# A change to a kernel

A Trainium2 kernel in raw Bass. Each change is traced through the code before it is run; then its result is given, and at the end why.

## The inputs

The reference program's inputs, by name, type and shape:

~~~text
x: float32 [32, 128, 128]
fside_Bx8_0: float32 [32, 8]
condB_sharedgateprob: float32 [32]
itok_B_0_15: int32 [32]
itok_B_0_63: int32 [32]
itok_B_0_2: int32 [32]
L0_cond_Wg: float32 [8, 128, 512]
L0_cond_Wu: float32 [8, 128, 512]
L0_cond_Wd: float32 [8, 512, 128]
L0_cond_Sg: float32 [128, 512]
L0_cond_Su: float32 [128, 512]
L0_cond_Sd: float32 [512, 128]
L1_cond_fc1_w: float32 [512, 128]
L1_cond_fc1_b: float32 [512]
L1_cond_fc2_w: float32 [96, 512]
L1_cond_fc2_b: float32 [96]
L1_cond_experts_w: float32 [16, 32, 512]
L1_cond_experts_b: float32 [16, 32]
L2_cond_W: float32 [64, 128, 128]
L2_cond_b: float32 [64, 128]
L3_cond_Wi0: float32 [5, 128, 512]
L3_cond_Wi1: float32 [5, 128, 512]
L3_cond_Wo: float32 [5, 512, 128]
L3_cond_sWi0: float32 [128, 512]
L3_cond_sWi1: float32 [128, 512]
L3_cond_sWo: float32 [512, 128]
L3_cond_g0: float32 [256, 128]
L3_cond_g1: float32 [128, 2]
~~~

## The kernel

This version passes the check below. Parts that the changes do not touch are left out, as marked.

~~~python
from contextlib import ExitStack
import concourse.bass as bass
from concourse import mybir
F32 = mybir.dt.float32
F32R = mybir.dt.float32r
# ... lines 6 to 12 stand in the diff
GT = GB * P
NG = B // GB
NPAIR = NG // 2
FC = 4
F = FC * P
NE = 8
ROUNDS = NE + 1
E1 = 16
PART = 32
SHARED = P - PART
E2 = 64
# ... lines 24 to 29 stand in the diff
EXP_STEP = 4 * F
RBUF = RING_AT + 2 * FC * 2 * GT
def reach(eng, sem, value):
    if isinstance(value, int) and value <= 0:
        return
    eng.wait_ge(sem, value)
def build_kernel(nc, x, fside, sgate, idx1, idx2, idx3, Wg, Wu, Wd, Sg, Su, Sd,
                 fc1_w, fc1_b, fc2_w, fc2_b, ex_w, ex_b, W2, b2,
                 Wi0, Wi1, Wo, sWi0, sWi1, sWo, g0, g1, out):
    with ExitStack() as ctx:
# ... lines 40 to 43 left out
        def sem(name):
            return ctx.enter_context(nc.semaphore(name))
        psG = [bank("psG0"), bank("psG1")]
        psU = [bank("psU0"), bank("psU1")]
        psY = [bank("psY0"), bank("psY1")]
        psX = [bank("psX0"), bank("psX1")]
        xT = sb("xT", [P, B * P])
        xhi = sb("xhi", [P, B * P], F32R)
        xlo = sb("xlo", [P, B * P], F32R)
        rbuf = sb("rbuf", [P, RBUF], F32R)
        raw = sb("raw", [P, 2, WSET])
        act = sb("act", [P, 2, GT])
        hid = sb("hid", [P, 4, GT])
        h1 = sb("h1", [P, 2, FC, GT])
        ident = sb("ident", [P, P])
        gates = sb("gates", [P, ROUNDS * B])
        fs = sb("fs", [P, B * NE])
        omg = sb("omg", [P, B])
        fc1hi = sb("fc1hi", [P, F], F32R)
        fc1lo = sb("fc1lo", [P, F], F32R)
        fc1T = sb("fc1T", [P, F])
        fc1b = sb("fc1b", [P, FC])
        exT = sb("exT", [P, E1, FC, PART])
        w2 = sb("w2", [P, 2, GB, FC, P])
        bias1 = sb("bias1", [P, B])
        bias2 = sb("bias2", [P, B])
        idxs = sb("idxs", [1, 3, B], I32)
        hot = sb("hot", [E2, 2, B])
        wcat = sb("wcat", [P, 2, GB, P])
# ... lines 73 to 77 left out
        idxb = sb("idxb", [E2, 2, B], I32)
        idxf = sb("idxf", [E2, 2, B])
        row_id = sb("row_id", [E2, 1], I32)
        row_f = sb("row_f", [E2, 1])
        table1 = sb("table1", [E1, P])
        table2 = sb("table2", [E2, P])
        e0r = sb("e0r", [2 * GB, P])
        g1s = sb("g1s", [P, 2])
# ... lines 86 to 96 left out
        xtok = h1f.rearrange("p (b d) -> p b d", b=B)
# ... lines 98 to 103 left out
        exraw = woe[:, :, :, :].rearrange("p e c n -> p (e c n)")[:, 0:4 * F].rearrange("p (r f) -> p r f", r=4)
        fc2raw = wcat[0:SHARED, 0, :, :].rearrange("p j n -> p (j n)")
        fc1raw = wcat[:, 1, :, :]
        def wset(par, lo, q, c):
            at = SET_AT[par] + lo * WSET + q * F + c * P
            return rbuf[:, at:at + P]
        def shid(c, lo):
            return (xlo if lo else xhi)[:, c * GT:(c + 1) * GT]
        def ring(half, c, lo):
            at = RING_AT + (half * FC + c) * 2 * GT + lo * GT
# ... lines 114 to 119 stand in the diff
        ident_ok, hot_ok = sem("ident_ok"), sem("hot_ok")
        xt_ready, xt_done, xhi_done, xlo_done = sem("xt_ready"), sem("xt_done"), sem("xhi_done"), sem("xlo_done")
        gates_ok, g1b_ok = sem("gates_ok"), sem("g1b_ok")
        tr_ready, tr_done, fc1hi_ok, fc1lo_ok, fc2_ok = (sem("tr_ready"), sem("tr_done"), sem("fc1hi_ok"),
                                                         sem("fc1lo_ok"), sem("fc2_ok"))
        bias_ready, bias_ok = sem("bias_ready"), sem("bias_ok")
        whi_done, wlo_done = sem("whi_done"), sem("wlo_done")
        g_ready, u_ready, d_done = sem("g_ready"), sem("u_ready"), sem("d_done")
        silu_done, mul_done, hi_done, lo_done, y_added = (sem("silu_done"), sem("mul_done"), sem("hi_done"),
                                                          sem("lo_done"), sem("y_added"))
# ... lines 130 to 136 stand in the diff
        shi, slo, s_ready, s_out = sem("shi"), sem("slo"), sem("s_ready"), sem("s_out")
        t_ready, t_out, e_done, e_ready, e_out = (sem("t_ready"), sem("t_out"), sem("e_done"), sem("e_ready"),
                                                  sem("e_out"))
        gate_pe, gate_dve, gate_exp, z_done, z_ready, o_done = (sem("gate_pe"), sem("gate_dve"), sem("gate_exp"),
                                                                sem("z_done"), sem("z_ready"), sem("o_done"))
        TL0 = ROUNDS * TILES
        block = ctx.enter_context(nc.Block())
        @block.sync
        def _(sp):
            def load_raw(par, gate, up, down, free):
                if free is not None:
                    sp.wait_ge(wlo_done, free)
                for q, w in ((0, gate), (1, up)):
# ... lines 150 to 168 stand in the diff
                         Wd[bass.ds(2 * p - 1, 1)].rearrange("a d f -> (a d) f"), 6 * p - 3)
                load_raw(1, Wg[bass.ds(2 * p, 1)].rearrange("a d f -> (a d) f"),
                         Wu[bass.ds(2 * p, 1)].rearrange("a d f -> (a d) f"),
                         Wd[bass.ds(2 * p, 1)].rearrange("a d f -> (a d) f"), 6 * p)
            load_raw(0, Wg[NE - 1], Wu[NE - 1], Wd[NE - 1], 3 * (ROUNDS - 2))
            load_raw(1, sWi0, sWi1, sWo, 3 * (ROUNDS - 1))
            sp.wait_ge(tr_done, 6)
            for e in range(E3):
                sp.dma_start(woe[:, e, :, :], Wo[e].rearrange("(c p) d -> p c d", p=P)).then_inc(wo_in, 16)
# ... lines 178 to 181 left out
            def load_piece(half, e, free):
                if free is not None:
                    sp.wait_ge(plo_done, free)
                w = (Wi0, Wi1)[half]
                src = w[e] if isinstance(e, int) else w[bass.ds(e, 1)].rearrange("a d f -> (a d) f")
                sp.dma_start(raw[:, half, 0:F], src).then_inc(p_in[half], 16)
            sp.wait_ge(idx_in, 48)
            for half in range(2):
                for j in range(GB):
                    load_cat(bass.ds(half * GB + j, 1), half, j)
# ... lines 192 to 205 stand in the diff
                for half in range(2):
                    sp.wait_ge(o_done, 2 * GB * p + GB * (half + 1))
                    b0 = 8 * p + half * GB
                    dst = out[b0:b0 + GB] if isinstance(p, int) else out[bass.ds(b0, GB)]
                    sp.dma_start(dst.rearrange("b n d -> n b d"), osb[:, half, :, :]).then_inc(out_sem[half], 16)
# ... lines 211 to 215 left out
        def _(pool):
# ... lines 217 to 226 left out
            def expert_columns(b, half, j, free):
                n = pool.value_load(idxs[0:1, 0, b], min_val=0, max_val=E1 - 1)
                if free is not None:
                    pool.wait_ge(l1_ready, free)
                pool.tensor_copy(w2[:, half, j, :, SHARED:P],
                                 exT[:, bass.ds(n, 1), :, :].rearrange("p a c n -> p (a c) n")).then_inc(w2_ready, 1)
            for s in range(2 * GB):
                expert_columns(bass.ds(s, 1), s // GB, s % GB, None)
            with pool.Fori(1, NPAIR) as p:
                for s in range(2 * GB):
# ... lines 237 to 268 stand in the diff
                    sc.activation(act[:, c % 2, :], psG[c % 2][:, :], ACT.Silu).then_inc(silu_done, 1)
# ... lines 270 to 334 stand in the diff
                    if stream:
                        sc.wait_ge(g3, K + 1)
                        reach(sc, mul3, K - 1)
                        sc.activation(act[:, k % 2, :], psG[k % 2][:, :], ACT.Gelu_apprx_tanh).then_inc(gelu3, 1)
# ... lines 339 to 350 left out
                    if k == 1 and not first:
                        sc.wait_ge(d_done, 4 * g + TL0)
                        reach(sc, z_done, 4 * g - 8)
                        sc.activation(ssb[:, 1 - half, :, :].rearrange("p j n -> p (j n)"), psY[0][:, :], ACT.Copy) \
                            .then_inc(s_out, 1)
                    if k == 4 and not first:
                        sc.wait_ge(e_done, 4 * g)
# ... lines 358 to 369 stand in the diff
                l3_slot(2 * p, 0)
                l3_slot(2 * p + 1, 1, mix=p - 1)
            l3_slot(NG - 2, 0)
            l3_slot(NG - 1, 1, last=True, mix=NPAIR - 2)
            l3_slot(NG, 0, stream=False)
            gate_exp_of(NPAIR - 1)
        @block.vector
# ... lines 377 to 388 stand in the diff
            def x_lo(g):
                ve.wait_ge(xhi_done, g + 1)
# ... lines 391 to 456 stand in the diff
            for a in range(2):
                ve.tensor_copy(g1b[:, a, :], g1s[:, a:a + 1].to_broadcast([P, P])).then_inc(g1b_ok, 1)
# ... lines 459 to 474 stand in the diff
            def residual(g, src, bias, done):
                for j in range(GB):
                    xb = xT[:, bass.ds(g * GT + j * P, P)]
# ... lines 478 to 507 stand in the diff
            def gate_columns(p):
                ve.wait_ge(gate_pe, 3 * p + 1)
                ve.tensor_copy(gE[:, :], psX[1][:, 0:2 * GB]).then_inc(gate_dve, 1)
                ve.wait_ge(s_out, 2 * p + 2)
                ve.tensor_copy(gS[:, :], ssb[:, :, :, 0:1].rearrange("p a j n -> p (a j n)")).then_inc(gate_dve, 1)
            def gate_relu(p):
                ve.wait_ge(gate_pe, 3 * p + 2)
                ve.tensor_scalar(ghid[:, :], psX[1][:, 8:8 + 2 * GB], 0.0, None, ALU.max).then_inc(gate_dve, 1)
# ... lines 516 to 563 left out
            def l3_slot(g, half, p=None):
                for k in range(8):
# ... lines 566 to 568 left out
                    if k % 2 == 0:
                        reach(ve, slo, 4 * g + (k // 2 - 1))
                    else:
                        reach(ve, t_ready, 4 * g + (k // 2 - 1))
                    ve.tensor_tensor(hid[:, k % 4, :], act[:, k % 2, :], psU[k % 2][:, :], ALU.mult).then_inc(mul3, 1)
# ... lines 574 to 584 stand in the diff
                for half in range(2):
                    l3_slot(2 * p + half, half, p - 1)
            for half in range(2):
                l3_slot(NG - 2 + half, half, NPAIR - 2)
# ... lines 589 to 592 left out
        def _(pe):
            def three(bank_, whi, wlo, mhi, mlo, start, stop):
                pe.matmul(bank_, whi, mhi, start=start, stop=False)
# ... lines 596 to 685 stand in the diff
            pe.wait_ge(fc2_ok, 2 * GB - 1)
            for g in range(2):
                if g == 1:
                    pe.wait_ge(y_added, TL0)
                l1_slot(g, g, 0)
# ... lines 691 to 698 stand in the diff
                n = expert_of(g, j)
                mhi, mlo = xs_hi[:, half, j * P:(j + 1) * P], xs_lo[:, half, j * P:(j + 1) * P]
                for bank_, w, free, done in ((psG, 0, gelu3, g3), (psU, 1, mul3, u3)):
# ... lines 702 to 704 left out
                    three(bank_[1][:, :], mhi, mlo, whi, wlo, True, True).then_inc(done, 1)
# ... lines 706 to 734 left out
            def mix(p, half, k):
# ... lines 736 to 745 left out
                if (half, k) == (1, 0):
                    pe.wait_ge(gate_dve, 9 * p + 3)
                    for a in range(2):
                        mm = pe.matmul(psX[1][:, 16 + a * 2 * GB:16 + (a + 1) * 2 * GB], g1b[:, a, :], ghid[:, :],
                                       start=True, stop=True)
                    mm.then_inc(gate_pe, 1)
                for a in range(2):
                    if (half, k) == (1, 2 + 2 * a):
                        pe.wait_ge(z_done, 8 * p + (4 * a + 4))
                        reach(pe, o_done, 8 * p + 4 * a)
                        for j in range(GB):
                            mm = pe.transpose(psX[1][:, j * P:(j + 1) * P], z[:, a, j, :], ident[:, :])
                        mm.then_inc(z_ready, 1)
            def l3_slot(g, half, p=None, first=False, stream=True):
                for k in range(8):
                    if stream:
# ... lines 762 to 767 stand in the diff
                    if k % 2 == 1:
                        if (not first or k >= 5) and (stream or k <= 3):
                            expert_down(*((g, k // 2 - 2) if k >= 5 else (g - 1, k // 2 + 2)))
                        if (not first or k >= 3) and (stream or k <= 1):
# ... lines 772 to 780 stand in the diff
            l3_slot(1, 1)
            with pe.Fori(1, NPAIR - 1) as p:
                for half in range(2):
# ... lines 784 to 810 left out
~~~

## The check

Each version is built for the chip and then run in the instruction-level simulator with its race detector on. The run must end, and the outputs must be finite and agree with the reference within bounds. A version can fail by a data race, a semaphore race, a deadlock, NaN or inf, wrong values, a read of memory that it has not written, or a refusal by the build. The simulator fills memory that was never written with NaN and refuses most reads of bytes that still belong to an earlier tile. The race detector takes semaphore waits and drains, with what follows from them, as order. Queue order serves between TensorE's matmuls and transposes, except in the row-tile case below; on another engine it does not order a compute instruction's write after an earlier compute instruction's read, whatever the distance. It also counts as data races, when nothing orders them, two engines on one PSUM bank and 32-partition quadrant, reads included; two matmuls from different row tiles of one tiling mode into one bank and quadrant; and two Pool instructions in which different Q7 cores both read or both write the same 16 partitions, the cores being counted from each operand's start partition. A wait on an engine's compute instruction covers its earlier compute instructions. Most reads of SBUF or PSUM bytes last written under another tensor's name are refused, padding included.

## Change 1, to the kernel above

~~~diff
--- before.py
+++ after.py
@@ -6,7 +6,6 @@
 I32 = mybir.dt.int32
 ALU = mybir.AluOpType
 ACT = mybir.ActivationFunctionType
-AX = mybir.AxisListType
 P = 128
 B = 32
 GB = 4
@@ -24,6 +23,7 @@
 E3 = 5
 WSET = 3 * F
 TILES = NG * FC
+L1W_TILE = 24
 SET_AT = [2 * WSET, 0]
 RING_AT = 4 * WSET
 EXP_AT = 2 * WSET
@@ -114,6 +114,7 @@
             return rbuf[:, at:at + GT]
         x_in = [sem(f"x_in{g}") for g in range(NG)]
         small_in, idx_in, l1w_in, g_in = sem("small_in"), sem("idx_in"), sem("l1w_in"), sem("g_in")
+        first_in = [sem("first_in0"), sem("first_in1"), sem("first_in2")]
         raw_in = [sem("raw_in0"), sem("raw_in1")]
         cat_in = [sem("cat_in0"), sem("cat_in1")]
         wo_in, e0_in, out_sem = sem("wo_in"), sem("e0_in"), [sem("out_sem0"), sem("out_sem1")]
@@ -130,7 +131,7 @@
         fc_ready, gelu_done, l1_ready, l2_ready = sem("fc_ready"), sem("gelu_done"), sem("l1_ready"), sem("l2_ready")
         x1hi, x1lo, x2_done, x3_done, w2_ready = (sem("x1hi"), sem("x1lo"), sem("x2_done"), sem("x3_done"),
                                                   sem("w2_ready"))
-        p_in = [sem("p_in0"), sem("p_in1")]
+        p_in, last_in = [sem("p_in0"), sem("p_in1")], sem("last_in")
         phi_done, plo_done = sem("phi_done"), sem("plo_done")
         xshi, xslo = sem("xshi"), sem("xslo")
         g3, u3, gelu3, mul3 = sem("g3"), sem("u3"), sem("gelu3"), sem("mul3")
@@ -150,19 +151,37 @@
                     sp.dma_start(raw[:, par, q * F:(q + 1) * F], w).then_inc(raw_in[par], 16)
                 sp.dma_start(raw[:, par, 2 * F:3 * F].rearrange("p (c d) -> p c d", c=FC),
                              down.rearrange("(c p) d -> p c d", p=P)).then_inc(raw_in[par], 16)
-            for g in range(2):
+            def load_x(g):
                 sp.dma_start(xtok[:, g * GB:(g + 1) * GB, :],
                              x[g * GB:(g + 1) * GB].rearrange("b n d -> n b d")).then_inc(x_in[g], 16)
-            load_raw(0, Sg, Su, Sd, None)
-            for g in range(2, NG):
-                sp.dma_start(xtok[:, g * GB:(g + 1) * GB, :],
-                             x[g * GB:(g + 1) * GB].rearrange("b n d -> n b d")).then_inc(x_in[g], 16)
+            load_x(0)
+            sp.dma_start(raw[:, 0, 0:F], Sg).then_inc(first_in[0], 16)
+            sp.dma_start(raw[:, 0, F:2 * F], Su).then_inc(first_in[1], 16)
+            load_x(1)
+            sp.dma_start(raw[:, 0, 2 * F:3 * F].rearrange("p (c d) -> p c d", c=FC),
+                         Sd.rearrange("(c p) d -> p c d", p=P)).then_inc(first_in[2], 16)
+            load_x(2)
+            sp.dma_start(gates[:, 0:B], sgate.partition_broadcast(P)).then_inc(small_in, 16)
+            sp.dma_start(fs[:, :], fside.rearrange("b e -> (b e)").partition_broadcast(P)).then_inc(small_in, 16)
+            for g in range(3, NG):
+                load_x(g)
             load_raw(1, Wg[0], Wu[0], Wd[0], None)
             sp.dma_start(exraw, ex_w.rearrange("e p f -> (e p) f").rearrange("(r q) f -> q r f", q=P)) \
                 .then_inc(l1w_in, 16)
             sp.dma_start(fc2raw, fc2_w).then_inc(l1w_in, 16)
             sp.dma_start(fc1raw, fc1_w.rearrange("(c q) d -> q c d", q=P)).then_inc(l1w_in, 16)
+            sp.dma_start(idxb[:, 0, :], idx1.partition_broadcast(E2)).then_inc(g_in, 16)
+            sp.dma_start(idxb[:, 1, :], idx2.partition_broadcast(E2)).then_inc(g_in, 16)
+            sp.dma_start(table1[:, SHARED:P], ex_b).then_inc(g_in, 16)
+            sp.dma_start(table1[:, 0:SHARED], fc2_b.partition_broadcast(E1)).then_inc(g_in, 16)
+            sp.dma_start(table2[:, :], b2).then_inc(g_in, 16)
+            with nc.allow_non_contiguous_dma(reason="128 x 4 and 128 x 2 numbers"):
+                sp.dma_start(fc1b[:, :], fc1_b.rearrange("(c p) -> p c", p=P)).then_inc(g_in, 16)
+                sp.dma_start(g1s[:, :], g1).then_inc(g_in, 16)
             sp.dma_start(g0s[:, :, :], g0.rearrange("(a p) d -> p a d", p=P)).then_inc(g_in, 16)
+            sp.dma_start(idxs[0:1, 0, :], idx1.rearrange("(a b) -> a b", a=1)).then_inc(idx_in, 16)
+            sp.dma_start(idxs[0:1, 1, :], idx2.rearrange("(a b) -> a b", a=1)).then_inc(idx_in, 16)
+            sp.dma_start(idxs[0:1, 2, :], idx3.rearrange("(a b) -> a b", a=1)).then_inc(idx_in, 16)
             with sp.Fori(1, NPAIR) as p:
                 load_raw(0, Wg[bass.ds(2 * p - 1, 1)].rearrange("a d f -> (a d) f"),
                          Wu[bass.ds(2 * p - 1, 1)].rearrange("a d f -> (a d) f"),
@@ -192,14 +211,14 @@
             sp.wait_ge(wlo_done, 3 * (ROUNDS + 1))
             for half in range(2):
                 load_piece(half, 0, None)
+            for half in range(2):
+                sp.dma_start(raw[:, half, F:2 * F], (Wi0, Wi1)[half][E3 - 1]).then_inc(last_in, 16)
             with sp.Fori(1, NPAIR) as p:
                 for half in range(2):
                     load_piece(half, p, 2 * p + half - 1)
                     sp.wait_ge(l2_ready, 2 * p + half - 1)
                     for j in range(GB):
                         load_cat(bass.ds(8 * p + (half * GB + j), 1), half, j)
-            for half in range(2):
-                load_piece(half, E3 - 1, 2 * (E3 - 1) + half - 1)
             def finish_pair(p):
                 sp.wait_ge(e_out, 2 * p + 2)
                 sp.dma_start(e0r[:, :], esb[0:1, :, :, :].rearrange("o a j n -> o (a j) n")).then_inc(e0_in, 16)
@@ -237,32 +256,15 @@
                     expert_columns(bass.ds(8 * p + s, 1), s // GB, s % GB, 8 * p + (s - 7))
         @block.scalar
         def _(sc):
-            sc.dma_start(gates[:, 0:B], sgate.partition_broadcast(P)).then_inc(small_in, 16)
-            sc.dma_start(fs[:, :], fside.rearrange("b e -> (b e)").partition_broadcast(P)).then_inc(small_in, 16)
-            sc.dma_start(idxs[0:1, 0, :], idx1.rearrange("(a b) -> a b", a=1)).then_inc(idx_in, 16)
-            sc.dma_start(idxs[0:1, 1, :], idx2.rearrange("(a b) -> a b", a=1)).then_inc(idx_in, 16)
-            sc.dma_start(idxs[0:1, 2, :], idx3.rearrange("(a b) -> a b", a=1)).then_inc(idx_in, 16)
-            with nc.allow_non_contiguous_dma(reason="128 x 4 and 128 x 2 numbers"):
-                sc.dma_start(fc1b[:, :], fc1_b.rearrange("(c p) -> p c", p=P)).then_inc(g_in, 16)
-                sc.dma_start(g1s[:, :], g1).then_inc(g_in, 16)
-            sc.dma_start(idxb[:, 0, :], idx1.partition_broadcast(E2)).then_inc(g_in, 16)
-            sc.dma_start(idxb[:, 1, :], idx2.partition_broadcast(E2)).then_inc(g_in, 16)
-            sc.dma_start(table1[:, SHARED:P], ex_b).then_inc(g_in, 16)
-            sc.dma_start(table1[:, 0:SHARED], fc2_b.partition_broadcast(E1)).then_inc(g_in, 16)
-            sc.dma_start(table2[:, :], b2).then_inc(g_in, 16)
-            for q in range(3):
-                sc.wait_ge(raw_in[0], 48)
+            def x_hi(g):
+                sc.wait_ge(xt_done, g + 1)
+                sc.activation(xhi[:, g * GT:(g + 1) * GT], xT[:, g * GT:(g + 1) * GT], ACT.Copy).then_inc(xhi_done, 1)
+            def first_hi(q):
+                sc.wait_ge(first_in[q], 16)
                 sc.activation(rbuf[:, SET_AT[0] + q * F:SET_AT[0] + (q + 1) * F], raw[:, 0, q * F:(q + 1) * F],
                               ACT.Copy).then_inc(whi_done, 1)
-                if q < 2:
-                    sc.wait_ge(xt_done, q + 1)
-                    sc.activation(xhi[:, q * GT:(q + 1) * GT], xT[:, q * GT:(q + 1) * GT], ACT.Copy) \
-                        .then_inc(xhi_done, 1)
-            for g in range(2, NG):
-                sc.wait_ge(xt_done, g + 1)
-                sc.activation(xhi[:, g * GT:(g + 1) * GT], xT[:, g * GT:(g + 1) * GT], ACT.Copy) \
-                    .then_inc(xhi_done, 1)
-            def slot(T, half, c, gu=True, hi=True):
+            def slot(p, s, hi=True, gu=True):
+                T, c = 64 * p + s, s % FC
                 if gu:
                     sc.wait_ge(g_ready, T + 1)
                     reach(sc, mul_done, T - 1)
@@ -270,65 +272,71 @@
                 if hi:
                     sc.wait_ge(mul_done, T)
                     reach(sc, d_done, T - 8)
-                    h, k = (half, c - 1) if c else (1 - half, FC - 1)
-                    sc.activation(ring(h, k, 0), hid[:, k, :], ACT.Copy).then_inc(hi_done, 1)
-            def pair(T0, head=False, split=None):
-                for half in range(2):
-                    for c in range(FC):
-                        slot(T0 + (4 * half + c), half, c, hi=not (head and half + c == 0))
-                        if split and half == 0 and c == 1:
-                            par, gp, loaded, over = split
-                            sc.wait_ge(raw_in[par], loaded)
-                            reach(sc, d_done, over)
-                            sc.activation(rbuf[:, bass.ds((gp - 1) * F + SET_AT[par], F)],
-                                          raw[:, par, bass.ds((gp - 1) * F, F)], ACT.Copy).then_inc(whi_done, 1)
-            pair(0, head=True)
-            with sc.Fori(1, NPAIR) as gp:
-                pair(8 * gp, split=(1, gp, 48, 0))
+                    k = (s - 1) % FC
+                    sc.activation(ring((s - 1) // FC % 2, k, 0), hid[:, k, :], ACT.Copy).then_inc(hi_done, 1)
+            def split_third(p, r, third):
+                par = (r + 1) % 2
+                sc.wait_ge(raw_in[par], 48 * p + 48 * ((r + 1 + par) // 2))
+                reach(sc, d_done, 64 * p + TILES * r)
+                at = SET_AT[par] + third * F
+                sc.activation(rbuf[:, at:at + F], raw[:, par, third * F:(third + 1) * F], ACT.Copy) \
+                    .then_inc(whi_done, 1)
+            def round_(p, r):
+                for t in range(TILES):
+                    s = TILES * r + t
+                    slot(p, s, hi=s > 0)
+                    if r == 0 and t + 1 < NG:
+                        x_hi(t + 1)
+                    if t % 8 == 1 and t > 8:
+                        split_third(p, r, t // 8 - 1)
+            x_hi(0)
+            for q in range(3):
+                first_hi(q)
+            round_(0, 0)
             sc.wait_ge(tr_done, 6)
             sc.activation(fc1hi[:, :], fc1T[:, :], ACT.Copy).then_inc(fc1hi_ok, 1)
             with sc.Fori(0, NE // 2) as p:
-                for k in range(2):
-                    pair(64 * p + 32 * (k + 1))
-                    with sc.Fori(1, NPAIR) as gp:
-                        pair(64 * p + 8 * gp + 32 * (k + 1),
-                             split=(k, gp, 48 * p + 96, 64 * p + 32 * (k + 1)))
-            slot(TL0, 0, 0, gu=False)
+                for r in (1, 2):
+                    round_(p, r)
             def split_x1(g):
                 sc.wait_ge(y_added, 4 * g + (TL0 - TILES + 4))
                 sc.wait_ge(u_ready, 4 * g + (TL0 - TILES + 4))
                 sc.activation(xhi[:, bass.ds(g * GT, GT)], xT[:, bass.ds(g * GT, GT)], ACT.Copy).then_inc(x1hi, 1)
-            def l1_slot(g, half, e):
-                if not isinstance(g, int) or g < NG:
+            def l1_slot(g, half, e, last=False):
+                if True:
                     for c in range(FC):
                         sc.wait_ge(fc_ready, 4 * g + (c + 1))
                         if c == 0:
                             reach(sc, l1_ready, 4 * g - 4)
                         sc.activation(h1[:, half, c, :], psG[c % 2][:, :], ACT.Gelu, bias=fc1b[:, c:c + 1]) \
                             .then_inc(gelu_done, 1)
-                        if c == 1 and (not isinstance(g, int) or g + 1 < NG):
-                            split_x1(g + 1)
-                if e is not None:
-                    sc.wait_ge(p_in[half], 16 * e + 16)
-                    sc.wait_ge(d_done, TL0)
-                    at = EXP_AT + half * 2 * F
-                    sc.activation(rbuf[:, bass.ds(e * EXP_STEP + at, F)], raw[:, half, 0:F], ACT.Copy) \
-                        .then_inc(phi_done, 1)
+                        if c == 1 and (not isinstance(g, int) or g + 2 < NG):
+                            split_x1(g + 2)
+                sc.wait_ge(p_in[half], 16 * e + 16)
+                sc.wait_ge(d_done, TL0)
+                at = EXP_AT + half * 2 * F
+                sc.activation(rbuf[:, bass.ds(e * EXP_STEP + at, F)], raw[:, half, 0:F], ACT.Copy) \
+                    .then_inc(phi_done, 1)
+                if last:
+                    sc.wait_ge(last_in, 32)
+                    at += (E3 - 1) * EXP_STEP
+                    sc.activation(rbuf[:, at:at + F], raw[:, half, F:2 * F], ACT.Copy).then_inc(phi_done, 1)
             sc.wait_ge(g_in, 16 * 8)
             split_x1(0)
+            slot(0, TL0, gu=False)
+            split_x1(1)
             for half in range(2):
                 l1_slot(half, half, 0)
             with sc.Fori(1, NPAIR - 1) as p:
                 for half in range(2):
                     l1_slot(2 * p + half, half, p)
-            for half in range(2):
-                l1_slot(NG - 2 + half, half, NPAIR - 1)
-            for half in range(2):
-                l1_slot(NG + half, half, E3 - 1)
             def split_x3(g, half):
                 sc.wait_ge(x3_done, 4 * g + 4)
                 reach(sc, u3, 8 * g - 8)
                 sc.activation(xs_hi[:, half, :], xT[:, bass.ds(g * GT, GT)], ACT.Copy).then_inc(xshi, 1)
+            for half in range(2):
+                l1_slot(NG - 2 + half, half, NPAIR - 1, last=True)
+            split_x3(0, 0)
             def l3_slot(g, half, first=False, last=False, stream=True, mix=None):
                 for k in range(8):
                     K = 8 * g + k
@@ -358,12 +366,11 @@
                         reach(sc, o_done, 4 * g - 8)
                         sc.activation(esb[:, 1 - half, :, :].rearrange("p j n -> p (j n)"), psY[1][:, :], ACT.Copy) \
                             .then_inc(e_out, 1)
-                    if k == 6 and not last and stream:
+                    if k == 2 and not last and stream:
                         split_x3(g + 1, 1 - half)
             def gate_exp_of(p):
                 sc.wait_ge(gate_dve, 9 * p + 6)
                 sc.activation(gexp[:, :, :], gdiff[:, :, :], ACT.Exp).then_inc(gate_exp, 1)
-            split_x3(0, 0)
             l3_slot(0, 0, first=True)
             l3_slot(1, 1)
             with sc.Fori(1, NPAIR - 1) as p:
@@ -377,12 +384,6 @@
         def _(ve):
             def split_lo(dst, value, hi, done):
                 ve.tensor_tensor(dst, value, hi.bitcast(F32), ALU.subtract).then_inc(done, 1)
-            ve.wait_ge(small_in, 32)
-            ve.tensor_scalar(omg[:, :], gates[:, 0:B], -1.0, 1.0, ALU.mult, ALU.add).then_inc(gates_ok, 1)
-            ve.wait_ge(gates_ok, 1)
-            ve.tensor_tensor(gates[:, B:ROUNDS * B].rearrange("p (e b) -> p e b", e=NE),
-                             fs[:, :].rearrange("p (b e) -> p e b", e=NE),
-                             omg[:, :].unsqueeze(1).to_broadcast([P, NE, B]), ALU.mult).then_inc(gates_ok, 1)
             def x_out(g):
                 ve.wait_ge(xt_ready, g + 1)
                 ve.tensor_copy(xT[:, g * GT:(g + 1) * GT], psX[g % 2][:, :]).then_inc(xt_done, 1)
@@ -391,66 +392,89 @@
                 ve.wait_ge(xt_done, g + 1)
                 split_lo(xlo[:, g * GT:(g + 1) * GT], xT[:, g * GT:(g + 1) * GT], xhi[:, g * GT:(g + 1) * GT],
                          xlo_done)
-            for g in range(NG):
-                x_out(g)
-                if g < 3:
-                    ve.wait_ge(whi_done, g + 1)
-                    ve.wait_ge(raw_in[0], 48)
-                    split_lo(rbuf[:, SET_AT[0] + WSET + g * F:SET_AT[0] + WSET + (g + 1) * F],
-                             raw[:, 0, g * F:(g + 1) * F], rbuf[:, SET_AT[0] + g * F:SET_AT[0] + (g + 1) * F],
-                             wlo_done)
-                if g:
-                    x_lo(g - 1)
-            x_lo(NG - 1)
-            def slot(T, half, c, gu=True, lo=True, add=None):
-                if gu:
-                    ve.wait_ge(silu_done, T + 1)
-                    ve.wait_ge(u_ready, T + 1)
-                    reach(ve, lo_done, T - 3)
-                    ve.tensor_tensor(hid[:, c, :], act[:, c % 2, :], psU[c % 2][:, :], ALU.mult).then_inc(mul_done, 1)
-                if lo:
-                    ve.wait_ge(hi_done, T)
-                    ve.wait_ge(mul_done, T)
-                    reach(ve, d_done, T - 8)
-                    h, k = (half, c - 1) if c else (1 - half, FC - 1)
-                    split_lo(ring(h, k, 1), hid[:, k, :], ring(h, k, 0), lo_done)
-                if add:
-                    groups, col = add
-                    ve.wait_ge(d_done, 4 * groups)
-                    xb = xT[:, bass.ds(col, P)]
-                    ve.scalar_tensor_tensor(out=xb, in0=psY[half][:, c * P:(c + 1) * P],
-                                            scalar=gates[:, bass.ds(T - 8, 1)], in1=xb,
-                                            op0=ALU.mult, op1=ALU.add).then_inc(y_added, 1)
-            def pair(T0, G0, col, head=False, split=None):
-                for half in range(2):
-                    for c in range(FC):
-                        at = 4 * half + c
-                        slot(T0 + at, half, c, lo=not (head and at == 0),
-                             add=None if head else (G0 + half - 1, col + at * P))
-                        if split and half == 0 and c == 2:
-                            par, gp, third = split
-                            ve.wait_ge(whi_done, third)
-                            split_lo(rbuf[:, bass.ds((gp - 1) * F + (SET_AT[par] + WSET), F)],
-                                     raw[:, par, bass.ds((gp - 1) * F, F)],
-                                     rbuf[:, bass.ds((gp - 1) * F + SET_AT[par], F)], wlo_done)
-            pair(0, 0, 0, head=True)
-            with ve.Fori(1, NPAIR) as gp:
-                pair(8 * gp, 2 * gp, 8 * P * gp - 8 * P, split=(1, gp, gp + 3))
-            for i in range(4):
+            def first_lo(q):
+                ve.wait_ge(whi_done, q + 1)
+                ve.wait_ge(first_in[q], 16)
+                split_lo(rbuf[:, SET_AT[0] + WSET + q * F:SET_AT[0] + WSET + (q + 1) * F],
+                         raw[:, 0, q * F:(q + 1) * F], rbuf[:, SET_AT[0] + q * F:SET_AT[0] + (q + 1) * F], wlo_done)
+            def weigh():
+                ve.wait_ge(small_in, 32)
+                ve.tensor_scalar(omg[:, :], gates[:, 0:B], -1.0, 1.0, ALU.mult, ALU.add).then_inc(gates_ok, 1)
+                ve.wait_ge(gates_ok, 1)
+                ve.tensor_tensor(gates[:, B:ROUNDS * B].rearrange("p (e b) -> p e b", e=NE),
+                                 fs[:, :].rearrange("p (b e) -> p e b", e=NE),
+                                 omg[:, :].unsqueeze(1).to_broadcast([P, NE, B]), ALU.mult).then_inc(gates_ok, 1)
+            def add_piece(p, s):
+                T, c = 64 * p + s, s % FC
+                ve.wait_ge(d_done, T - (8 - FC) - c)
+                xb = xT[:, (s - 8) % B * P:((s - 8) % B + 1) * P]
+                ve.scalar_tensor_tensor(out=xb, in0=psY[s // FC % 2][:, c * P:(c + 1) * P],
+                                        scalar=gates[:, bass.ds(T - 8, 1)], in1=xb,
+                                        op0=ALU.mult, op1=ALU.add).then_inc(y_added, 1)
+            def lo_part(p, s):
+                T, k, half = 64 * p + s, (s - 1) % FC, (s - 1) // FC % 2
+                ve.wait_ge(hi_done, T)
+                ve.wait_ge(mul_done, T)
+                reach(ve, d_done, T - 8)
+                split_lo(ring(half, k, 1), hid[:, k, :], ring(half, k, 0), lo_done)
+            def slot(p, s, head=False):
+                T, c = 64 * p + s, s % FC
+                ve.wait_ge(silu_done, T + 1)
+                ve.wait_ge(u_ready, T + 1)
+                reach(ve, lo_done, T - 3)
+                ve.tensor_tensor(hid[:, c, :], act[:, c % 2, :], psU[c % 2][:, :], ALU.mult).then_inc(mul_done, 1)
+                if not head or s > 0:
+                    lo_part(p, s)
+                if not head or s >= 8:
+                    add_piece(p, s)
+            def third_lo(p, r, third):
+                par = (r + 1) % 2
+                ve.wait_ge(whi_done, 6 * p + (3 * (r + 1) + third + 1))
+                at = SET_AT[par] + third * F
+                split_lo(rbuf[:, at + WSET:at + WSET + F], raw[:, par, third * F:(third + 1) * F],
+                         rbuf[:, at:at + F], wlo_done)
+            def l1_weights(i):
                 ve.wait_ge(tr_ready, i + 1)
-                ve.tensor_copy(exT[:, 4 * i:4 * i + 4, :, :].rearrange("p e c n -> p c e n"),
-                               psX[i % 2][:, :].rearrange("p (c e n) -> p c e n", c=FC, e=4)).then_inc(tr_done, 1)
-            ve.wait_ge(tr_ready, 5)
-            ve.tensor_copy(w2[:, 0, 0, :, 0:SHARED],
-                           psX[0][:, 0:FC * SHARED].rearrange("p (c n) -> p c n", c=FC)).then_inc(tr_done, 1)
-            ve.wait_ge(tr_ready, 6)
-            ve.tensor_copy(fc1T[:, :], psX[1][:, :]).then_inc(tr_done, 1)
-            ve.wait_ge(hot_ok, 1)
-            ve.wait_ge(g_in, 16 * 8)
-            ve.tensor_copy(row_f[:, :], row_id[:, :]).then_inc(hot_ok, 1)
-            ve.tensor_copy(idxf[:, :, :], idxb[:, :, :]).then_inc(hot_ok, 1)
-            ve.wait_ge(hot_ok, 3)
-            ve.tensor_scalar(hot[:, :, :], idxf[:, :, :], row_f[:, 0:1], None, ALU.is_equal).then_inc(hot_ok, 1)
+                if i < 4:
+                    dst = exT[:, 4 * i:4 * i + 4, :, :].rearrange("p e c n -> p c e n")
+                    src = psX[i % 2][:, :].rearrange("p (c e n) -> p c e n", c=FC, e=4)
+                elif i == 4:
+                    dst = w2[:, 0, 0, :, 0:SHARED]
+                    src = psX[0][:, 0:FC * SHARED].rearrange("p (c n) -> p c n", c=FC)
+                else:
+                    dst, src = fc1T[:, :], psX[1][:, :]
+                ve.tensor_copy(dst, src).then_inc(tr_done, 1)
+            def one_hot():
+                ve.wait_ge(hot_ok, 1)
+                ve.wait_ge(g_in, 16 * 8)
+                ve.tensor_copy(row_f[:, :], row_id[:, :]).then_inc(hot_ok, 1)
+                ve.tensor_copy(idxf[:, :, :], idxb[:, :, :]).then_inc(hot_ok, 1)
+                ve.wait_ge(hot_ok, 3)
+                ve.tensor_scalar(hot[:, :, :], idxf[:, :, :], row_f[:, 0:1], None, ALU.is_equal).then_inc(hot_ok, 1)
+            def round_(p, r):
+                for t in range(TILES):
+                    s = TILES * r + t
+                    slot(p, s, head=r == 0)
+                    if r == 0:
+                        if t == 0:
+                            first_lo(2)
+                        if t + 1 < NG:
+                            x_out(t + 1)
+                        if 0 < t < NG:
+                            x_lo(t)
+                        if t == 2:
+                            weigh()
+                        if t == 12:
+                            one_hot()
+                        if L1W_TILE < t <= L1W_TILE + 6:
+                            l1_weights(t - L1W_TILE - 1)
+                    if t % 8 == 2 and t > 8:
+                        third_lo(p, r, t // 8 - 1)
+            x_out(0)
+            x_lo(0)
+            for q in range(2):
+                first_lo(q)
+            round_(0, 0)
             ve.wait_ge(bias_ready, 2)
             ve.tensor_copy(bias1[:, :], psX[0][:, 0:B]).then_inc(bias_ok, 1)
             ve.tensor_copy(bias2[:, :], psX[1][:, 0:B]).then_inc(bias_ok, 1)
@@ -459,16 +483,8 @@
             ve.wait_ge(fc1hi_ok, 1)
             split_lo(fc1lo[:, :], fc1T[:, :], fc1hi[:, :], fc1lo_ok)
             with ve.Fori(0, NE // 2) as p:
-                for k in range(2):
-                    T0 = 64 * p + 32 * (k + 1)
-                    G0 = 16 * p + 8 * (k + 1)
-                    pair(T0, G0, 24 * P)
-                    with ve.Fori(1, NPAIR) as gp:
-                        pair(64 * p + 8 * gp + 32 * (k + 1), 16 * p + 2 * gp + 8 * (k + 1), 8 * P * gp - 8 * P,
-                             split=(k, gp, 6 * p + gp + (6 + 3 * k)))
-            slot(TL0, 0, 0, gu=False, add=(TL0 // FC - 1, 24 * P))
-            for at in range(1, 8):
-                slot(TL0 + at, at // 4, at % 4, gu=False, lo=False, add=(TL0 // FC + at // 4 - 1, (24 + at) * P))
+                for r in (1, 2):
+                    round_(p, r)
             def x1_lo(g):
                 ve.wait_ge(x1hi, g + 1)
                 split_lo(xlo[:, bass.ds(g * GT, GT)], xT[:, bass.ds(g * GT, GT)], xhi[:, bass.ds(g * GT, GT)], x1lo)
@@ -478,30 +494,41 @@
                     ve.scalar_tensor_tensor(out=xb, in0=src[:, j * P:(j + 1) * P],
                                             scalar=bias[:, bass.ds(4 * g + j, 1)], in1=xb,
                                             op0=ALU.add, op1=ALU.add).then_inc(done, 1)
-            def in_range(g, a, b):
-                return not isinstance(g, int) or a <= g <= b
-            def l1_slot(g, half, e):
-                if in_range(g, 3, NG + 2):
-                    ve.wait_ge(l2_ready, g - 2)
-                    residual(g - 3, psX[1 - half], bias2, x3_done)
-                if in_range(g, 0, NG - 2):
-                    x1_lo(g + 1)
-                if e is not None:
-                    ve.wait_ge(phi_done, 2 * e + half + 1)
-                    at = EXP_AT + half * 2 * F
-                    split_lo(rbuf[:, bass.ds(e * EXP_STEP + (at + F), F)], raw[:, half, 0:F],
-                             rbuf[:, bass.ds(e * EXP_STEP + at, F)], plo_done)
-                if in_range(g, 1, NG):
-                    ve.wait_ge(l1_ready, 4 * g)
-                    residual(g - 1, psY[1 - half], bias1, x2_done)
-            ve.wait_ge(bias_ok, 2)
-            ve.wait_ge(y_added, TL0)
-            x1_lo(0)
-            for g in range(NG + 3):
-                l1_slot(g, g % 2, g // 2 if g < 2 * E3 else None)
             def x3_lo(g, half):
                 ve.wait_ge(xshi, g + 1)
                 split_lo(xs_lo[:, half, :], xT[:, bass.ds(g * GT, GT)], xs_hi[:, half, :], xslo)
+            def add_l1(g):
+                ve.wait_ge(l1_ready, 4 * g + 4)
+                residual(g, psY[g % 2], bias1, x2_done)
+            def add_l2(g):
+                ve.wait_ge(l2_ready, g + 1)
+                residual(g, psX[g % 2], bias2, x3_done)
+            def piece_lo(e, half, at_raw, count):
+                ve.wait_ge(phi_done, count)
+                at = EXP_AT + half * 2 * F
+                split_lo(rbuf[:, e * EXP_STEP + (at + F):e * EXP_STEP + (at + 2 * F)], raw[:, half, at_raw:at_raw + F],
+                         rbuf[:, e * EXP_STEP + at:e * EXP_STEP + (at + F)], plo_done)
+            def l1_slot(g, half, e):
+                if g >= 3:
+                    add_l2(g - 3)
+                if g + 2 < NG:
+                    x1_lo(g + 2)
+                last = g >= NG - 2
+                piece_lo(e, half, 0, 2 * e + 1 + (2 if last else 1) * half)
+                if last:
+                    piece_lo(E3 - 1, half, F, 2 * e + 2 + 2 * half)
+                if g >= 1:
+                    add_l1(g - 1)
+            x1_lo(0)
+            lo_part(0, TL0)
+            x1_lo(1)
+            for at in range(8):
+                add_piece(0, TL0 + at)
+            ve.wait_ge(bias_ok, 2)
+            ve.wait_ge(y_added, TL0)
+            for g in range(NG):
+                l1_slot(g, g % 2, g // 2)
+            x3_lo(0, 0)
             def gate_step(op, done, n):
                 ve.wait_ge(gate_dve, done)
                 op().then_inc(gate_dve, 1)
@@ -574,11 +601,14 @@
                     if k % 2 == 1:
                         ve.wait_ge(shi, 4 * g + (k // 2 + 1))
                         split_lo(shid(k // 2, 1), hid[:, (k - 1) % 4, :], shid(k // 2, 0), slo)
+                    if isinstance(g, int) and g == 0 and k in after:
+                        after[k]()
                     if p is not None:
                         mix(p, half, k)
-                    if k == 7 and in_range(g, 0, NG - 2):
+                    if k == 3 and not (isinstance(g, int) and g == NG - 1):
                         x3_lo(g + 1, 1 - half)
-            x3_lo(0, 0)
+            add_l2(NG - 3)
+            after = {2: lambda: add_l2(NG - 2), 4: lambda: add_l1(NG - 1), 6: lambda: add_l2(NG - 1)}
             for half in range(2):
                 l3_slot(half, half)
             with ve.Fori(1, NPAIR - 1) as p:
@@ -596,90 +626,96 @@
                 pe.matmul(bank_, wlo, mhi, start=False, stop=False)
                 return pe.matmul(bank_, whi, mlo, start=False, stop=stop)
             pe.wait_ge(ident_ok, 2)
-            for g in range(NG):
+            def x_turn(g):
                 pe.wait_ge(x_in[g], 16)
                 reach(pe, xt_done, g - 1)
                 for j in range(GB):
                     mm = pe.transpose(psX[g % 2][:, j * P:(j + 1) * P], xtok[:, g * GB + j, :], ident[:, :])
                 mm.then_inc(xt_ready, 1)
-            def slot(T, half, c, wpar, col, dpar=None, gu=True):
-                if gu:
-                    for bank_, q, free, done in ((psG, 0, silu_done, g_ready), (psU, 1, mul_done, u_ready)):
-                        reach(pe, free, T - 1)
-                        three(bank_[c % 2][:, :], wset(wpar, 0, q, c), wset(wpar, 1, q, c),
-                              xhi[:, bass.ds(col, GT)], xlo[:, bass.ds(col, GT)], True, True).then_inc(done, 1)
-                if dpar is not None:
-                    pe.wait_ge(lo_done, T - 3)
-                    if c == 0:
-                        reach(pe, y_added, T - 8)
-                    three(psY[1 - half][:, :], wset(dpar, 0, 2, c), wset(dpar, 1, 2, c),
-                          ring(1 - half, c, 0), ring(1 - half, c, 1), c == 0, c == FC - 1).then_inc(d_done, 1)
-            def pair(T0, col, wpar, dpar0):
-                for half in range(2):
-                    for c in range(FC):
-                        slot(T0 + (4 * half + c), half, c, wpar, col + half * GT, wpar if half else dpar0)
-            pe.wait_ge(wlo_done, 3)
-            for half in range(2):
-                pe.wait_ge(xlo_done, half + 1)
-                for c in range(FC):
-                    slot(4 * half + c, half, c, 0, half * GT, 0 if half else None)
-            pe.wait_ge(xlo_done, NG)
-            with pe.Fori(1, NPAIR) as gp:
-                pair(8 * gp, gp * (2 * GT), 0, 0)
-            pe.wait_ge(l1w_in, 48)
-            for i in range(4):
+            def down(p, s):
+                T, c, half = 64 * p + s, s % FC, (s - 4) // FC % 2
+                dpar = (s - 4) // TILES % 2
+                pe.wait_ge(lo_done, T - 3)
+                if c == 0:
+                    reach(pe, y_added, T - 8)
+                three(psY[half][:, :], wset(dpar, 0, 2, c), wset(dpar, 1, 2, c),
+                      ring(half, c, 0), ring(half, c, 1), c == 0, c == FC - 1).then_inc(d_done, 1)
+            def slot(p, s, head=False):
+                T, c, wpar, col = 64 * p + s, s % FC, s // TILES % 2, s % TILES // FC * GT
+                for q, bank_, free, done in ((0, psG, silu_done, g_ready), (1, psU, mul_done, u_ready)):
+                    reach(pe, free, T - 1)
+                    if head and s == 0:
+                        pe.wait_ge(wlo_done, q + 1)
+                    three(bank_[c % 2][:, :], wset(wpar, 0, q, c), wset(wpar, 1, q, c),
+                          xhi[:, col:col + GT], xlo[:, col:col + GT], True, True).then_inc(done, 1)
+                if not head or s >= 4:
+                    down(p, s)
+            def l1_weights(i):
                 reach(pe, tr_done, i - 1)
                 for c in range(FC):
-                    mm = pe.transpose(psX[i % 2][:, c * P:(c + 1) * P], exraw[:, i, c * P:(c + 1) * P], ident[:, :])
+                    if i < 4:
+                        mm = pe.transpose(psX[i % 2][:, c * P:(c + 1) * P], exraw[:, i, c * P:(c + 1) * P],
+                                          ident[:, :])
+                    elif i == 4:
+                        mm = pe.transpose(psX[0][:, c * SHARED:(c + 1) * SHARED], fc2raw[:, c * P:(c + 1) * P],
+                                          ident[0:SHARED, 0:SHARED])
+                    else:
+                        mm = pe.transpose(psX[1][:, c * P:(c + 1) * P], fc1raw[:, c, :], ident[:, :])
                 mm.then_inc(tr_ready, 1)
-            pe.wait_ge(tr_done, 3)
-            for c in range(FC):
-                mm = pe.transpose(psX[0][:, c * SHARED:(c + 1) * SHARED], fc2raw[:, c * P:(c + 1) * P],
-                                  ident[0:SHARED, 0:SHARED])
-            mm.then_inc(tr_ready, 1)
-            pe.wait_ge(tr_done, 4)
-            for c in range(FC):
-                mm = pe.transpose(psX[1][:, c * P:(c + 1) * P], fc1raw[:, c, :], ident[:, :])
-            mm.then_inc(tr_ready, 1)
+            x_turn(0)
+            for t in range(TILES):
+                if t % FC == 0 and t // FC < NG:
+                    pe.wait_ge(xlo_done, t // FC + 1)
+                if t == FC:
+                    pe.wait_ge(wlo_done, 3)
+                slot(0, t, head=True)
+                if t + 1 < NG:
+                    x_turn(t + 1)
+                if t == L1W_TILE:
+                    pe.wait_ge(l1w_in, 48)
+                if L1W_TILE <= t < L1W_TILE + 6:
+                    l1_weights(t - L1W_TILE)
             pe.wait_ge(hot_ok, 4)
             pe.wait_ge(tr_done, 6)
             pe.matmul(psX[0][:, 0:B], table1[:, :], hot[0:E1, 0, :], start=True, stop=True).then_inc(bias_ready, 1)
             pe.matmul(psX[1][:, 0:B], table2[:, :], hot[:, 1, :], start=True, stop=True).then_inc(bias_ready, 1)
             with pe.Fori(0, NE // 2) as p:
-                for k in range(2):
-                    pe.wait_ge(wlo_done, 6 * p + (6 + 3 * k))
-                    pair(64 * p + 32 * (k + 1), 0, 1 - k, k)
-                    with pe.Fori(1, NPAIR) as gp:
-                        pair(64 * p + 8 * gp + 32 * (k + 1), gp * (2 * GT), 1 - k, 1 - k)
+                for r in (1, 2):
+                    pe.wait_ge(wlo_done, 6 * p + 3 * (r + 1))
+                    for t in range(TILES):
+                        slot(p, TILES * r + t)
             for c in range(FC):
-                slot(TL0 + c, 0, c, 0, 0, 0, gu=False)
+                down(0, TL0 + c)
             def in_range(g, a, b):
                 return not isinstance(g, int) or a <= g <= b
+            def l1_down(g, half, c):
+                if c == 0:
+                    pe.wait_ge(gelu_done, 4 * g + 4)
+                    reach(pe, x2_done, 4 * g - 4)
+                pe.wait_ge(w2_ready, 4 * g + (c + 1))
+                for i in range(FC):
+                    mm = pe.matmul(psY[half][:, c * P:(c + 1) * P], w2[:, half, c, i, :],
+                                   h1[:, half, i, c * P:(c + 1) * P], start=i == 0, stop=i == FC - 1)
+                mm.then_inc(l1_ready, 1)
+            def l2(g, half, p):
+                pe.wait_ge(x2_done, 4 * g + 4)
+                pe.wait_ge(cat_in[half], 64 * p)
+                for j in range(GB):
+                    mm = pe.matmul(psX[half][:, j * P:(j + 1) * P], wcat[:, half, j, :],
+                                   xT[:, bass.ds(g * GT + j * P, P)], start=True, stop=True)
+                mm.then_inc(l2_ready, 1)
             def l1_slot(g, half, p):
                 for c in range(FC):
-                    if in_range(g, 0, NG - 1):
-                        if c == 0:
-                            pe.wait_ge(x1lo, g + 1)
-                        reach(pe, gelu_done, 4 * g + (c - 1))
-                        three(psG[c % 2][:, :], fc1hi[:, c * P:(c + 1) * P], fc1lo[:, c * P:(c + 1) * P],
-                              xhi[:, bass.ds(g * GT, GT)], xlo[:, bass.ds(g * GT, GT)], True, True) \
-                            .then_inc(fc_ready, 1)
+                    if c == 0:
+                        pe.wait_ge(x1lo, g + 1)
+                    reach(pe, gelu_done, 4 * g + (c - 1))
+                    three(psG[c % 2][:, :], fc1hi[:, c * P:(c + 1) * P], fc1lo[:, c * P:(c + 1) * P],
+                          xhi[:, bass.ds(g * GT, GT)], xlo[:, bass.ds(g * GT, GT)], True, True) \
+                        .then_inc(fc_ready, 1)
                     if in_range(g, 1, NG):
-                        if c == 0:
-                            pe.wait_ge(gelu_done, 4 * g)
-                            reach(pe, x2_done, 4 * g - 8)
-                        pe.wait_ge(w2_ready, 4 * g + (c - 3))
-                        for i in range(FC):
-                            mm = pe.matmul(psY[1 - half][:, c * P:(c + 1) * P], w2[:, 1 - half, c, i, :],
-                                           h1[:, 1 - half, i, c * P:(c + 1) * P], start=i == 0, stop=i == FC - 1)
-                        mm.then_inc(l1_ready, 1)
+                        l1_down(g - 1, 1 - half, c)
                 if in_range(g, 2, NG + 1):
-                    pe.wait_ge(x2_done, 4 * g - 4)
-                    pe.wait_ge(cat_in[half], 64 * p)
-                    for j in range(GB):
-                        mm = pe.matmul(psX[half][:, j * P:(j + 1) * P], wcat[:, half, j, :],
-                                       xT[:, bass.ds(g * GT + (j * P - 2 * GT), P)], start=True, stop=True)
-                    mm.then_inc(l2_ready, 1)
+                    l2(g - 2, half, p)
             pe.wait_ge(fc1lo_ok, 1)
             pe.wait_ge(bias_ok, 2)
             pe.wait_ge(silu_done, TL0)
@@ -691,8 +727,6 @@
             with pe.Fori(1, NPAIR) as p:
                 for half in range(2):
                     l1_slot(2 * p + half, half, p)
-            for half in range(2):
-                l1_slot(NG + half, half, NPAIR)
             def expert_of(g, j):
                 return pe.value_load(idxs[0:1, 2, bass.ds(4 * g + j, 1)], min_val=0, max_val=E3 - 1)
             def expert_in(g, half, j):
@@ -762,6 +796,8 @@
                         if k == 0:
                             pe.wait_ge(xslo, g + 1)
                         (expert_in if k % 2 else shared_in)(g, half, k // 2)
+                        if first:
+                            rest_of_l1(k)
                     late = not first or k >= 2
                     if k % 2 == 0 and late and (stream or k == 0):
                         shared_down(*((g, k // 2 - 1) if k else (g - 1, FC - 1)))
@@ -772,9 +808,18 @@
                             turn(*((g, k // 2 - 1) if k >= 3 else (g - 1, FC - 1)))
                     if p is not None:
                         mix(p, half, k)
+            def rest_of_l1(k):
+                if k < GB:
+                    l1_down(NG - 1, 1, k)
+                if k == 1:
+                    l2(NG - 2, 0, NPAIR)
+                    pe.wait_ge(x2_done, 4 * (NG - 1))
+                if k == 3:
+                    pe.wait_ge(x3_done, 4 * (NG - 1))
+                if k == 5:
+                    l2(NG - 1, 1, NPAIR)
             pe.wait_ge(plo_done, 2 * E3)
             pe.wait_ge(wo_in, 16 * E3)
-            pe.wait_ge(x3_done, B)
             pe.wait_ge(gelu_done, TILES)
             pe.wait_ge(g1b_ok, 2)
             l3_slot(0, 0, first=True)
~~~

### Trace

1. Hunks in order.
   - `AX` goes; `L1W_TILE = 24` and semaphores `first_in[0..2]`, `last_in` are new.
   - SP takes over the loads ACT issued. The first weight set signals `first_in`, and the last expert piece goes to `raw[:, half, F:2F]`.
   - ACT, DVE and PE: nested loops become unrolled rounds, with x turning and l1-weight turning inside round 0.
   - l1: ACT and DVE splits run two groups ahead. The l1/l2 tail moves into the first l3 slot (psX, psY).
   - `split_x3` and `x3_lo` move to k=2 and k=3.
   - Sizes: NG=8, NPAIR=4, TILES=32, TL0=288, F=512, WSET=1536.

2. Do the DMA totals still match? `g_in` gets idxb twice, table1 twice, table2, fc1b, g1s, g0s: 8×16=128, the waited value. `small_in` gets 32 and `idx_in` 48. All are issued before SP's first wait, so nothing there blocks. Each `first_in[q]` has one increment of 16.

3. `raw_in[0]` lost the first set.
   - `split_third` waits `48*p + 48*((r+1+par)//2)`. r=0 has par 1 and waits 48. r=1 has par 0 and waits 48p+48. r=2 has par 1 and waits 48p+96.
   - Loads on par 0 are Wg[1], [3], [5], [7], 192 in all; p=3, r=1 asks 192. Par 1 has Wg[0], [2], [4], [6] and sWi, 240; p=3, r=2 asks 240.
   - Later sets wait `wlo_done` 6p-3, 6p, 21 and 24, so no later DMA fills an earlier count.

4. Can round 0 start?
   - PE: `x_turn(0)`, then `slot(0,0)` waits xlo_done 1 and wlo_done 1, 2. DVE gives these by `x_out(0)`, `x_lo(0)`, `first_lo(0)`, `first_lo(1)`; ACT gives `x_hi(0)` and three `first_hi`.
   - At t=0 DVE waits silu_done 1 and u_ready 1, does `first_lo(2)`, then `x_out(1)` on xt_ready 2, which PE signals right after its slot 0. ACT `x_hi(1)` needs xt_done 2 from that.
   - At t=4 PE needs xlo_done 2 (DVE t=1) and wlo_done 3 (DVE t=0). At t=28 it needs xlo_done 8, done at DVE t=7. No cycle.

5. Does an add overwrite `xT` under an unordered `x_lo` read on the same engine? `add_piece` at T=8 waits d_done 4. PE issued those downs in t=4..7, after `xlo_done` 2. For group g the wait is d_done 4(g+1), behind xlo_done g+2 (or all 8). That orders the read. ACT's `x_hi` read is ordered by `x_lo`'s xhi_done wait.

6. psX reuse at t=24. `l1_weights(0)` writes psX[0], last read by `x_out(6)`; xlo_done 7 at t=24 follows it. `l1_weights(1)` writes psX[1]; slot 25's mul_done 24 wait covers DVE's earlier `x_out(7)`. Later trips wait tr_done i-1. DVE copies piece i at t=25+i, one tile after PE wrote it. Closed.

7. Rounds in the loop.
   - s=32: dpar=(28)//32=0, half=28//4%2=1, psY[1]; correct for the previous round's last group. s=64: dpar=1, wpar=0.
   - PE waits wlo_done 6p+3(r+1): 6 at p=0, r=1 and 27 at the end; DVE total is 30.
   - Set overwrite: `reach(sc, d_done, 64 * p + TILES * r)` covers the last down of the old set, which happens in slots 0..3 before ACT's t=9.
   - The ring write for tile T-1 waits d_done T-8, the down of tile T-9. `hid` reuse waits lo_done T-3. Gates columns end at 279 in the loop and 287 in the tail, inside 288.
   - `weigh` at t=2 precedes T=8; its product is first read at T=40, past cross-engine waits on later DVE work.

8. Hand-over at 288. ACT `split_x1(0)` needs y_added 260; DVE has 280 by T=287. ACT then does the hi part for tile 287 (ring half 1, k 3), and DVE `lo_part(0, TL0)` does the same. PE's four downs wait lo_done 285..288. DVE adds 288..295 wait d_done 284 and 288, columns 24..31, psY 0 then 1. u_ready 260+4g covers PE's old xhi reads.

9. l1 steady state, g=4.
   - PE fc needs x1lo 5 (DVE slot 2); `l1_down(3)` needs gelu_done 16 and x2_done 8 (DVE slot 2); `l2(2)` needs x2_done 12 (DVE slot 3). That wait also covers `add_l2(0)` on psX[0].
   - ACT reaches l1_ready 12. `split_x1(g+2)` stops at group 7, from loop trip g=5.
   - SP's piece for p=3 half 1 follows l2_ready 5 (PE slot 6), which does not need it.

10. Piece counts. phi_done runs 1..6 for g=0..5, then 7, 8 and 9, 10. `piece_lo` asks 7, 8 at g=6 and 2*3+1+2=9, 10 at g=7. plo_done ends at 10, the PE wait. p_in reaches 64, matching e=3; last_in 32 means both pieces. `raw[:, half, F:2F]` is loaded after wlo_done 30 and not overwritten.

11. The tail in the first l3 slot, where `pe.wait_ge(x3_done, B)` went.
   - k=0..3: `l1_down(7)` into psY[1], after x2_done 24.
   - k=1: `l2(6)` waits x2_done 28 and cat_in 256, into psX[0]. The same 28 frees psY[0] before `shared_down` at k=2.
   - k=3: x3_done 28 comes from DVE's `after[2]`, which waits l2_ready 7 (PE k=1); only then `turn` writes psX[0].
   - k=5: `l2(7)` waits x2_done 32 from `after[4]` (l1_ready 32, PE k=3); only then `expert_down` writes psY[1].
   - `after[6]` waits l2_ready 8 from PE k=5. No circular wait; each bank handover is covered.

12. Earlier x3 splits. ACT at k=2 of slot g waits u3 8g, so PE has finished with group g-1's half of xs. x3_done 8 is early for g=0, and 32 (g=6) is met in slot 0. DVE at k=3 waits xshi g+2. Group 8 is excluded on both sides.

13. Could l3 storage share bytes with h1, w2 or wcat, which the tail still reads? The declarations of xs_hi, xs_lo, ssb and z are left out. ssb's first write waits d_done past the tail. xs_hi was already written after only x3_done 4, so no visible line shows an overlap.

14. Weighing: no fault follows from the printed lines. The riskiest access is `expert_down` writing psY[1] at k=5 beside DVE's `add_l1(7)`; `pe.wait_ge(x2_done, 4 * g + 4)` inside `l2(NG - 1, 1, NPAIR)` closes it. The forecast is a pass, with hidden aliasing as the remaining doubt.

Verdict before the run: it passes the check (chance of passing: 82 in 100).

### Result

The version passed the check.

## Why change 1 passed

A near version failed with a data race:

~~~text
PsumBankConflict: PSUM bank conflict (core 0): Activation READ(psX0) and the earlier DVE READ(psX0) both use PSUM bank 6, partitions 0-31, and nothing orders them: the earlier instruction is DVE instruction #1 and engine Activation is only synchronized with DVE instructions through #0.
Prior Instruction I-2233 : DVE TensorCopy wait:S[xt_ready]>=1 out=[dt.float32@xT_set:[[4096, 128], [1, 512]]] in=[dt.float32@psX0_set:[[512, 128], [1, 512]]]  update:S[xt_done]++1
Current Instruction I-815 : ACT Activation wait:S[xt_ready]>=1 out=[dt.float32r@xhi_set:[[4096, 128], [1, 512]]] in=[dt.float32@psX0_set:[[512, 128], [1, 512]], 0, 1, 0] func=ActivationFunctionType.Copy  update:S[xhi_done]++1
~~~

From that version to this one:

~~~diff
--- before.py
+++ after.py
@@ -258,6 +258,6 @@
         def _(sc):
             def x_hi(g):
-                sc.wait_ge(xt_ready, g + 1)
-                sc.activation(xhi[:, g * GT:(g + 1) * GT], psX[g % 2][:, :], ACT.Copy).then_inc(xhi_done, 1)
+                sc.wait_ge(xt_done, g + 1)
+                sc.activation(xhi[:, g * GT:(g + 1) * GT], xT[:, g * GT:(g + 1) * GT], ACT.Copy).then_inc(xhi_done, 1)
             def first_hi(q):
                 sc.wait_ge(first_in[q], 16)
@@ -630,5 +630,4 @@
                 pe.wait_ge(x_in[g], 16)
                 reach(pe, xt_done, g - 1)
-                reach(pe, xhi_done, g - 1)
                 for j in range(GB):
                     mm = pe.transpose(psX[g % 2][:, j * P:(j + 1) * P], xtok[:, g * GB + j, :], ident[:, :])
~~~

The easiest place to break is the first turn of x, now interleaved with round 0. PE transposes group g into `psX[g % 2]` and increments `xt_ready`. In `x_out`, DVE waits `xt_ready` at g+1, copies the bank into `xT`, then increments `xt_done`. ACT's `x_hi` waits `sc.wait_ge(xt_done, g + 1)` and reads `xT[:, g * GT:(g + 1) * GT]`, which is SBUF. So DVE is the bank's only reader, and `reach(pe, xt_done, g - 1)` alone frees it for PE's next transposes.

The near version made ACT read `psX[g % 2]` directly after `xt_ready`. The message shows both instructions with `wait:S[xt_ready]>=1`, both reading psX0 in bank 6, with nothing ordering them. Its extra `reach(pe, xhi_done, g - 1)` protected the bank from PE's later write, but did not separate the two readers.

The deciding rule is in the check, in the message and in the Trainium skill's PSUM page: two engines on one bank and quadrant collide even when both only read. That page reports an error on every execute for ScalarE reads against VectorE reads whose streams overlapped on trn2. The kernel before the change had the same `xt_done` wait and `xT` source.

The trace in hindsight. The forecast was right. Step 4 came nearest, with "ACT `x_hi(1)` needs xt_done 2 from that". It used the wait only to rule out a deadlock, though, and never asked whether ACT and DVE could meet on `psX`. Step 6 covers reuse of psX from t=24, not the turns of groups 2 to 7 behind `reach(pe, xt_done, g - 1)`. Step 11 rests on left-out bodies for `turn` (psX[0]) and `expert_down` (psY[1]); the printed `esb` copy out of `psY[1]` supports the second. Step 13 rests on left-out declarations. The pass settles its aliasing doubt for the simulator.

To carry over. When a split or copy is moved between reading PSUM and reading an SBUF copy, list every engine that reads the bank. Two engines that read one bank and quadrant and are released by the same semaphore need an order between them, in addition to the wait that frees the bank for TensorE.
